# A change to a kernel

A Trainium2 kernel in raw Bass. Each change is traced through the code before it is run; then its result is given, and at the end why.

## The inputs

From the reference program:

~~~python
kernel_name = 'mk_cond_seq_d1_seqx_r8_de44b3'
~~~

The reference program's inputs, by name, type and shape:

~~~text
x: float32 [8, 128, 256]
pos_BxS: int32 [8, 128]
cond_2048: float32 [8, 256]
L0_cond_ln1_w: float32 [256]
L0_cond_ln1_tw: float32 [256, 256]
L0_cond_ln2_w: float32 [256]
L0_cond_ln2_tw: float32 [256, 256]
L0_cond_Wq: float32 [256, 256]
L0_cond_Wk: float32 [32, 256]
L0_cond_Wv: float32 [32, 256]
L0_cond_Wo: float32 [256, 256]
L0_cond_Wg: float32 [1024, 256]
L0_cond_Wu: float32 [1024, 256]
L0_cond_Wd: float32 [256, 1024]
~~~

## The kernel

This version passes the check below.

~~~python
from contextlib import ExitStack
import numpy as np
import concourse.bass as bass
from concourse import mybir
F32 = mybir.dt.float32
F32R = mybir.dt.float32r
I32 = mybir.dt.int32
ALU = mybir.AluOpType
ACT = mybir.ActivationFunctionType
AX = mybir.AxisListType
P = 128
B, S, D = 8, 128, 256
HEADS, HD = 8, 32
INTER = 1024
EPS = 1e-6
ROPE_BASE = 10000.0
T = B * S
KT = D // P
QKV = HEADS * HD + 2 * HD
NR = HEADS + 1
HALF = HD // 2
PAIRS = B // 2
HT = T // 2
HB = B // 2
IT = INTER // P
WIDE = 512
SCALE = float(np.float32(1.0) / np.sqrt(np.float32(HD)))
TWO_PI = 2.0 * np.pi
def _cut(x, bits):
    e = np.floor(np.log2(x)) - (bits - 1)
    return float(np.floor(x / 2.0 ** e) * 2.0 ** e)
PI_1 = _cut(TWO_PI, 9)
PI_2 = _cut(TWO_PI - PI_1, 9)
PI_3 = float(np.float32(TWO_PI - PI_1 - PI_2))
ROUND = 1.5 * 2.0 ** 23
COARSE = 256.0
PI_LOW = float(np.nextafter(np.float32(np.pi), np.float32(0)))
C_COND, C_LN1, C_LN2, C_FREQ = 0, KT * B, KT * B + KT, KT * B + 2 * KT
C_SMALL = C_FREQ + HALF
C_IDENT, C_MASK, C_SEL = 0, P, P + HEADS
C_CONST = C_SEL + 2 * P
CHUNKS = 1 + 3 * (IT // 2)
W_RING = 6
WARM_UPS = (9, 7, 2)
STACK = 3
KD = STACK * HD
QK_RING = 4
TAB_STEPS = 13
ACT_WEIGHTS = (1, 1, 0, 1, 1, 1, 0, 2)
POOL_WEIGHTS = (1, 1, 0, 1, 0, 0, 0, 0)
SIN_TABLE = "trig_and_small"
MROWS = 2 * 2 * HEADS
assert KD + MROWS == P
def block_program(nc, smalls, pos, x_t, tw1, tw2, wqkv, weights, consts, out_t):
    with ExitStack() as ctx:
        def sb(name, shape, dt=F32):
            return ctx.enter_context(nc.sbuf_tensor(name, shape, dt))
        def sem(name):
            return ctx.enter_context(nc.semaphore(name))
        small = sb("small", [P, C_SMALL])
        pos_i = sb("pos_i", [P, B], I32)
        const = sb("const", [P, C_CONST])
        x = sb("x", [P, KT, T])
        tw1_s = sb("tw1_s", [P, KT, D])
        tw2_s = sb("tw2_s", [P, KT, D])
        wqkv_s, wqkv_h, wqkv_l = (sb("wqkv_" + n, [P, KT, QKV], d) for n, d in (("s", F32), ("h", F32R), ("l", F32R)))
        w_s = sb("w_s", [P, W_RING, WIDE])
        w_h = sb("w_h", [P, CHUNKS, WIDE], F32R)
        w_l = sb("w_l", [P, CHUNKS, WIDE], F32R)
        ones = sb("ones", [P, P])
        eps = sb("eps", [P, 1])
        gain1 = sb("gain1", [P, KT, B])
        gain2 = sb("gain2", [P, KT, B])
        norm = sb("norm", [P, KT, HT])
        norm_h = sb("norm_h", [P, KT, T], F32R)
        norm_l = sb("norm_l", [P, KT, T], F32R)
        square = sb("square", [P, KT, HT])
        square_h, square_l = sb("square_h", [P, HT], F32R), sb("square_l", [P, HT], F32R)
        ones_r = sb("ones_r", [P, P], F32R)
        angle = sb("angle", [P, B, HALF])
        turns = sb("turns", [P, B, HALF])
        wrap = sb("wrap", [P, 2, B, HALF])
        trig = sb("trig", [P, 3, B, HALF])
        rms_ln = sb("rms_ln", [P, B])
        rstd1 = sb("rstd1", [P, B])
        by_cos = sb("by_cos", [P, NR, HD])
        by_sin = sb("by_sin", [P, NR, HD])
        turned = sb("turned", [P, 2, NR, HD])
        parts = sb("parts", [P, 2, NR, STACK, HD], F32R)
        v = sb("v", [P, B, HD])
        q_t = sb("q_t", [P, QK_RING, HEADS, S], F32R)
        k_t = sb("k_t", [P, QK_RING, S], F32R)
        top = sb("top", [P, 2, 2, HEADS])
        top_parts = sb("top_parts", [P, 2, 2, 2, HEADS], F32R)
        top_t = sb("top_t", [P, 2, S])
        prob = sb("prob", [P, 2, HEADS, S])
        sum_ln = sb("sum_ln", [P, KT * S])
        sum_inv = sb("sum_inv", [P, 2, KT * S])
        ctx_n = sb("ctx_n", [P, 2, KT, S])
        ctx_h = sb("ctx_h", [P, KT, T], F32R)
        ctx_l = sb("ctx_l", [P, KT, T], F32R)
        rstd2 = sb("rstd2", [P, HT])
        gate = sb("gate", [P, 2, WIDE])
        act = sb("act", [P, 2, WIDE])
        act_h = sb("act_h", [P, 3, WIDE], F32R)
        act_l = sb("act_l", [P, 3, WIDE], F32R)
        def bank(name):
            return ctx.enter_context(nc.psum_tensor(name, [P, WIDE], F32))
        a_ring = [bank(f"a_ring{i}") for i in range(2)]
        v_ring = [bank(f"v_ring{i}") for i in range(2)]
        s_ring = [bank(f"s_ring{i}") for i in range(2)]
        qkv_bank = bank("qkv_bank")
        pv_bank = bank("pv_bank")
        ld_small, ld_pos, ld_tw1, ld_tw2 = sem("ld_small"), sem("ld_pos"), sem("ld_tw1"), sem("ld_tw2")
        ld_x = [sem(f"ld_x{i}") for i in range(PAIRS)]
        ld_wqkv, ld_const = sem("ld_wqkv"), sem("ld_const")
        ld_w = [sem(f"ld_w{i}") for i in range(W_RING)]
        ones_ready, eps_ready, sel_ready = sem("ones_ready"), sem("eps_ready"), sem("sel_ready")
        onesr_ready = sem("onesr_ready")
        scale1_done, scale2_done, gain1_ready, gain2_ready = sem("scale1_done"), sem("scale2_done"), sem("gain1_ready"), sem("gain2_ready")
        tab_step = sem("tab_step")
        trig_ready, table_ready = sem("trig_ready"), sem("table_ready")
        sq_ready, ss_done, ln1_ready, rstd1_ready = sem("sq_ready"), sem("ss_done"), sem("ln1_ready"), sem("rstd1_ready")
        xg_ready, xh_ready, xl_ready = sem("xg_ready"), sem("xh_ready"), sem("xl_ready")
        xg_late_ready, xl_late_ready = sem("xg_late_ready"), sem("xl_late_ready")
        wqkvh_ready, wqkvl_ready = sem("wqkvh_ready"), sem("wqkvl_ready")
        wh_ready, wl_ready = sem("wh_ready"), sem("wl_ready")
        qkv_done, qkv_read = sem("qkv_done"), sem("qkv_read")
        rope_step = sem("rope_step")
        turned_ready, hi_ready, lo_ready = sem("turned_ready"), sem("hi_ready"), sem("lo_ready")
        lo0_ready = sem("lo0_ready")
        a_full, a_free = sem("a_full"), sem("a_free")
        v_full, v_free = sem("v_full"), sem("v_free")
        top_hi, top_ready, rows_ready, top_t_ready = sem("top_hi"), sem("top_ready"), sem("rows_ready"), sem("top_t_ready")
        s_full, s_free = sem("s_full"), sem("s_free")
        pv_done, sumln_ready, suminv_ready, ctxn_ready, ctxh_ready, ctxl_ready = (
            sem("pv_done"), sem("sumln_ready"), sem("suminv_ready"), sem("ctxn_ready"), sem("ctxh_ready"), sem("ctxl_ready"))
        wo1_done, x2_ready = sem("wo1_done"), sem("x2_ready")
        ctxl_last_ready = sem("ctxl_last_ready")
        sq2_ready, xg2_ready, rstd2_ready = sem("sq2_ready"), sem("xg2_ready"), sem("rstd2_ready")
        sq2sum_ready, sq2h_ready, sq2l_ready = sem("sq2sum_ready"), sem("sq2h_ready"), sem("sq2l_ready")
        h2_ready, h2h_ready, h2l_ready = sem("h2_ready"), sem("h2h_ready"), sem("h2l_ready")
        acth_ready, actl_ready = sem("acth_ready"), sem("actl_ready")
        down_done = sem("down_done")
        down0_done = sem("down0_done")
        y_ready, stored = sem("y_ready"), sem("stored")
        ident = const[:, C_IDENT:C_IDENT + P]
        def toks(b, n=1):
            return slice(b * S, (b + n) * S)
        def half(h):
            return slice(h * HT, (h + 1) * HT)
        def gate_chunk(i):
            return 1 + 3 * (i // 2)
        def qkv_of(b):
            return {1: s_ring[1], 2: s_ring[0]}.get(b, qkv_bank)
        def pv_of(b):
            return qkv_bank if b >= B - 3 and b % 2 else pv_bank
        A_ORDER, V_ORDER = [], []
        for s in range(B):
            A_ORDER += [("k", s), ("q", s, 0), ("q", s, 1)]
            if s % 2 == 0 and s >= 2:
                A_ORDER.append(("top", s // 2 - 1))
            V_ORDER += [("s1", s, 0), ("s1", s, 1)]
        A_ORDER += [("top", PAIRS - 1), ("ss", 0)]
        V_ORDER += [("wo", 0, 0), ("wo", 0, 1)]
        for h in range(2):
            for i in range(IT):
                A_ORDER.append(("g", h, i))
                V_ORDER.append(("u", h, i))
                if h == 0 and i == 4:
                    A_ORDER.append(("ss", 1))
        A_AT = {k: n for n, k in enumerate(A_ORDER)}
        V_AT = {k: n for n, k in enumerate(V_ORDER)}
        y_parts = [(0, half(0)), (1, half(0)), (0, half(1)), (1, toks(HB, 2)), (1, toks(HB + 2, 2))]
        block = ctx.enter_context(nc.Block())
        @block.sync
        def _(sp):
            sp.dma_start(small[:, :], smalls).then_inc(ld_small, 16)
            sp.dma_start(tw1_s[:, :, :], tw1.rearrange("(k p) n -> p k n", p=P)).then_inc(ld_tw1, 16)
            xd = x_t.rearrange("(k p) n -> p k n", p=P)
            for p in range(PAIRS):
                sp.dma_start(x[:, :, toks(2 * p, 2)], xd[:, :, toks(2 * p, 2)]).then_inc(ld_x[p], 16)
                if p == 0:
                    sp.dma_start(wqkv_s[:, :, :], wqkv.rearrange("(k p) n -> p k n", p=P)).then_inc(ld_wqkv, 16)
            sp.dma_start(const[:, :], consts).then_inc(ld_const, 16)
            sp.dma_start(tw2_s[:, :, :], tw2.rearrange("(k p) n -> p k n", p=P)).then_inc(ld_tw2, 16)
            for n in range(CHUNKS):
                if n >= W_RING:
                    sp.wait_ge(wl_ready, n - W_RING + 1)
                sp.dma_start(w_s[:, n % W_RING, :], weights[:, n, :]).then_inc(ld_w[n % W_RING], 16)
            od = out_t.rearrange("(k p) n -> p k n", p=P)
            for n, (m, cols) in enumerate(y_parts):
                sp.wait_ge(y_ready, n + 1)
                sp.dma_start(od[:, m, cols], x[:, m, cols]).then_inc(stored, 16)
            sp.wait_ge(stored, 16 * len(y_parts))
        @block.tensor
        def _(pe):
            def a_slot(key):
                n = A_AT[key]
                if n >= 2:
                    pe.wait_ge(a_free, n - 1)
                return a_ring[n % 2]
            def v_slot(key):
                n = V_AT[key]
                if n >= 2:
                    pe.wait_ge(v_free, n - 1)
                return v_ring[n % 2]
            def three_pass(dst, pairs, first=True, last=True):
                terms = [t for wh, wl, xh, xl in pairs for t in ((wh, xh), (wh, xl), (wl, xh))]
                for n, (w, d) in enumerate(terms):
                    mm = pe.matmul(dst, w, d, start=first and n == 0, stop=last and n == len(terms) - 1)
                return mm
            def scales(tw, ld, dst, done):
                pe.wait_ge(ld, 16)
                for m in range(KT):
                    for k in range(KT):
                        mm = pe.matmul(dst[:, m * B:(m + 1) * B], tw[:, k, m * P:(m + 1) * P],
                                       small[:, C_COND + k * B:C_COND + (k + 1) * B], start=k == 0, stop=k == KT - 1)
                mm.then_inc(done, 1)
            def project(b):
                pe.wait_ge(xh_ready, b // 2 + 1)
                if b < 2:
                    pe.wait_ge(xl_ready, 1)
                else:
                    pe.wait_ge(xl_late_ready, b // 2)
                if b >= 3:
                    pe.wait_ge(qkv_read, 1 if b == 3 else b)
                dst = qkv_of(b)[:, 0:QKV]
                terms = [t for k in range(KT) for t in (
                    (norm_h[:, k, toks(b)], wqkv_h[:, k, :]), (norm_l[:, k, toks(b)], wqkv_h[:, k, :]),
                    (norm_h[:, k, toks(b)], wqkv_l[:, k, :]))]
                for n, (w, d) in enumerate(terms):
                    mm = pe.matmul(dst, w, d, start=n == 0, stop=n == len(terms) - 1)
                mm.then_inc(qkv_done, 1)
            def turn_key(b):
                pe.wait_ge(hi_ready, 2 * (b + 1))
                if b == 0:
                    pe.wait_ge(lo0_ready, 2)
                else:
                    pe.wait_ge(lo_ready, 2 * b)
                dst = a_slot(("k", b))
                pe.transpose(dst[0:KD, 0:S], parts[:, b % 2, HEADS, :, :].rearrange("p a d -> p (a d)").bitcast(F32),
                             ident).then_inc(a_full, 1)
            def turn_queries(b, g):
                dst = a_slot(("q", b, g))
                for j in range(4):
                    mm = pe.transpose(dst[0:KD, j * S:(j + 1) * S],
                                      parts[:, b % 2, 4 * g + j, :, :].rearrange("p a d -> p (a d)").bitcast(F32), ident)
                mm.then_inc(a_full, 1)
            def scores(b, g):
                pe.wait_ge(a_free, A_AT[("q", b, g)] + 1)
                dst = v_slot(("s1", b, g))
                for j in range(4):
                    mm = pe.matmul(dst[:, j * S:(j + 1) * S], q_t[0:KD, b % QK_RING, 4 * g + j, :], k_t[0:KD, b % QK_RING, :],
                                   start=True, stop=True)
                mm.then_inc(v_full, 1)
            def turn_top(p):
                pe.wait_ge(top_ready, p + 1)
                dst = a_slot(("top", p))
                pe.matmul(dst[KD:P, 0:S], top_parts[:, p % 2, :, :, :].rearrange("p a b h -> p (a b h)").bitcast(F32),
                          ident, start=True, stop=True, tile_position=(0, KD)).then_inc(a_full, 1)
            def scores_t(b, g):
                pe.wait_ge(rows_ready, 2 * b + g + 1)
                n = 2 * b + g
                if n >= 2:
                    pe.wait_ge(s_free, n - 1)
                elif n == 0:
                    pe.wait_ge(qkv_read, 3)
                dst = s_ring[n % 2][:, :]
                heads = slice(4 * g, 4 * g + 4)
                pe.matmul(dst, k_t[:, b % QK_RING, :], q_t[:, b % QK_RING, heads, :].rearrange("p h t -> p (h t)"),
                          start=True, stop=True).then_inc(s_full, 1)
            def values(b):
                pe.wait_ge(s_free, 2 * b + 2)
                if b == B - 3:
                    pe.wait_ge(qkv_read, B)
                elif b >= 1:
                    pe.wait_ge(ctxn_ready, b if b < B - 3 else b - 1)
                for n, w in enumerate((v[:, b, :], ones[:, 0:HD])):
                    for t in range(KT):
                        for j in range(4):
                            at = n * KT * S + t * S
                            mm = pe.matmul(pv_of(b)[HD * j:HD * (j + 1), at:at + S], w, prob[:, b % 2, 4 * t + j, :],
                                           start=True, stop=True, tile_position=(0, HD * j))
                mm.then_inc(pv_done, 1)
            def out_project(h, m):
                pe.wait_ge(wl_ready, 1)
                pe.wait_ge(ctxh_ready, HB * (h + 1))
                pe.wait_ge(ctxl_ready, HB * (h + 1) - h)
                if h:
                    pe.wait_ge(ctxl_last_ready, 1)
                dst = pv_of(B - 2 + m) if h else v_slot(("wo", h, m))
                cols = [slice(k * D + m * P, k * D + (m + 1) * P) for k in range(KT)]
                three_pass(dst[:, :], [(w_h[:, 0, cols[k]], w_l[:, 0, cols[k]], ctx_h[:, k, half(h)], ctx_l[:, k, half(h)])
                                       for k in range(KT)]).then_inc(wo1_done if h else v_full, 1)
            def sum_squares():
                dst = a_slot(("ss", 0))
                for k in range(KT):
                    pe.wait_ge(sq2_ready, k + 1)
                    mm = pe.matmul(dst[:, :], ones[:, :], square[:, k, :], start=k == 0, stop=k == KT - 1)
                mm.then_inc(a_full, 1)
            def sum_squares_cut():
                pe.wait_ge(onesr_ready, 1)
                pe.wait_ge(sq2h_ready, 1)
                pe.wait_ge(sq2l_ready, 1)
                dst = a_slot(("ss", 1))
                pe.matmul(dst[:, :], ones_r[:, :], square_h[:, :], start=True, stop=False)
                pe.matmul(dst[:, :], ones_r[:, :], square_l[:, :], start=False, stop=True).then_inc(a_full, 1)
            def gate_up(h, i):
                pe.wait_ge(wl_ready, gate_chunk(i) + 2)
                for slot, key, n, full in ((a_slot, "g", gate_chunk(i), a_full), (v_slot, "u", gate_chunk(i) + 1, v_full)):
                    dst = slot((key, h, i))
                    cols = [slice(k * 2 * P + i % 2 * P, k * 2 * P + i % 2 * P + P) for k in range(KT)]
                    for k in range(KT):
                        if i == 0 and key == "g":
                            pe.wait_ge(h2h_ready, KT * h + k + 1)
                            pe.wait_ge(h2l_ready, KT * h + k + 1)
                        mm = three_pass(dst[:, :], [(w_h[:, n, cols[k]], w_l[:, n, cols[k]], norm_h[:, k, half(h)], norm_l[:, k, half(h)])],
                                        first=k == 0, last=k == KT - 1)
                    mm.then_inc(full, 1)
            def down(h, i):
                n = h * IT + i
                chunk = gate_chunk(i) + 2
                pe.wait_ge(wl_ready, chunk + 1)
                pe.wait_ge(actl_ready, n + 1)
                if i == 0 and h == 0:
                    pe.wait_ge(s_free, 2 * B)
                if i == 0 and h == 1:
                    pe.wait_ge(y_ready, KT)
                for m in range(KT):
                    r = slice(i % 2 * D + m * P, i % 2 * D + (m + 1) * P)
                    mm = three_pass(s_ring[m][:, :], [(w_h[:, chunk, r], w_l[:, chunk, r], act_h[:, n % 3, :], act_l[:, n % 3, :])],
                                    first=i == 0, last=i == IT - 1)
                    if m == 0 and i == IT - 1:
                        mm.then_inc(down0_done, 1)
                mm.then_inc(down_done, 1)
            def warm_up(n):
                for _ in range(n):
                    pe.matmul(s_ring[0][:, 0:P], ones[:, :], ones[:, :], start=True, stop=True)
            def first_squares(p):
                pe.wait_ge(sq_ready, p + 1)
                for b in range(2):
                    for k in range(KT):
                        mm = pe.matmul(pv_bank[:, 2 * p + b:2 * p + b + 1], square[:, k, toks(2 * (p % 2) + b)], ones[:, 0:1],
                                       start=k == 0, stop=k == KT - 1)
                mm.then_inc(ss_done, 1)
            pe.wait_ge(ones_ready, 1)
            warm_up(WARM_UPS[0])
            pe.wait_ge(ld_small, 16)
            scales(tw1_s, ld_tw1, v_ring[0], scale1_done)
            warm_up(WARM_UPS[1])
            pe.wait_ge(wqkvh_ready, 1)
            pe.wait_ge(wqkvl_ready, 1)
            project(0)
            first_squares(0)
            project(1)
            scales(tw2_s, ld_tw2, v_ring[1], scale2_done)
            first_squares(1)
            warm_up(WARM_UPS[2])
            pe.wait_ge(ld_const, 16)
            for s in range(B):
                turn_key(s)
                turn_queries(s, 0)
                if s == 3:
                    pe.wait_ge(sel_ready, QK_RING // 2)
                if s >= 3:
                    scores_t(s - 3, 0)
                turn_queries(s, 1)
                if s >= 3:
                    scores_t(s - 3, 1)
                if s % 2 == 0 and s >= 2:
                    turn_top(s // 2 - 1)
                if s == 0:
                    project(2)
                    first_squares(2)
                    pe.wait_ge(gain1_ready, KT)
                    pe.wait_ge(gain2_ready, KT)
                if s == 2:
                    first_squares(3)
                scores(s, 0)
                if s >= 3:
                    scores(s, 1)
                if 1 <= s < B - 2:
                    project(s + 2)
                if s == 3:
                    pe.wait_ge(ln1_ready, PAIRS)
                if s >= 3:
                    values(s - 3)
                else:
                    scores(s, 1)
            turn_top(PAIRS - 1)
            out_project(0, 0)
            scores_t(B - 3, 0)
            out_project(0, 1)
            scores_t(B - 3, 1)
            scores_t(B - 2, 0)
            sum_squares()
            scores_t(B - 2, 1)
            values(B - 3)
            values(B - 2)
            scores_t(B - 1, 0)
            scores_t(B - 1, 1)
            gate_up(0, 0)
            values(B - 1)
            gate_up(0, 1)
            out_project(1, 0)
            out_project(1, 1)
            for h in range(2):
                for i in range(IT):
                    if h == 1 or i >= 2:
                        gate_up(h, i)
                    if i >= 2:
                        down(h, i - 2)
                    if h == 0 and i == 4:
                        sum_squares_cut()
                down(h, IT - 2)
                down(h, IT - 1)
        @block.scalar
        def _(act_e):
            act_e.dma_start(pos_i[:, :], pos).then_inc(ld_pos, 16)
            def copy(dst, src):
                return nc.scalar.activation(dst, src, ACT.Copy)
            def cut_x(p):
                if p < 2:
                    act_e.wait_ge(xg_ready, p + 1)
                else:
                    act_e.wait_ge(xg_late_ready, p - 1)
                copy(norm_h[:, :, toks(2 * p, 2)], norm[:, :, toks(2 * (p % 2), 2)]).then_inc(xh_ready, 1)
            def square_x(p):
                act_e.wait_ge(ld_x[p], 16)
                if p >= 2:
                    act_e.wait_ge(ss_done, p - 1)
                nc.scalar.activation(square[:, :, toks(2 * (p % 2), 2)], x[:, :, toks(2 * p, 2)], ACT.Square).then_inc(sq_ready, 1)
            def cut_weight(n):
                act_e.wait_ge(ld_w[n % W_RING], 16 * (n // W_RING + 1))
                copy(w_h[:, n, :], w_s[:, n % W_RING, :]).then_inc(wh_ready, 1)
            def take(key):
                n = A_AT[key]
                act_e.wait_ge(a_full, n + 1)
                return a_ring[n % 2]
            def take_key(b):
                if b >= QK_RING:
                    act_e.wait_ge(s_full, 2 * (b - QK_RING) + 2)
                src = take(("k", b))
                copy(k_t[0:KD, b % QK_RING, :], src[0:KD, 0:S]).then_inc(a_free, 1)
            def take_queries(b, g):
                src = take(("q", b, g))
                copy(q_t[0:KD, b % QK_RING, 4 * g:4 * g + 4, :],
                     src[0:KD, :].rearrange("p (h t) -> p h t", h=4)).then_inc(a_free, 1)
            def take_top(p):
                src = take(("top", p))
                if p >= 2:
                    act_e.wait_ge(rows_ready, 4 * (p - 1))
                copy(top_t[KD:P, p % 2, :], src[KD:P, 0:S]).then_inc(a_free, 1)
            def exps(b, g):
                if b >= 2 and g == 0:
                    act_e.wait_ge(pv_done, b - 1)
                n = 2 * b + g
                act_e.wait_ge(s_full, n + 1)
                nc.scalar.activation(prob[:, b % 2, 4 * g:4 * g + 4, :], s_ring[n % 2][:, :].rearrange("p (h t) -> p h t", h=4),
                                     ACT.Exp, scale=SCALE).then_inc(s_free, 1)
            def log_sums(b):
                act_e.wait_ge(pv_done, b + 1)
                if b >= 1:
                    act_e.wait_ge(suminv_ready, b)
                nc.scalar.activation(sum_ln[:, :], pv_of(b)[:, KT * S:2 * KT * S], ACT.Ln).then_inc(sumln_ready, 1)
            def invert_sums(b):
                act_e.wait_ge(sumln_ready, b + 1)
                if b >= 2:
                    act_e.wait_ge(ctxn_ready, b - 1)
                nc.scalar.activation(sum_inv[:, b % 2, :], sum_ln[:, :], ACT.Exp, scale=-1.0).then_inc(suminv_ready, 1)
            def cut_ctx(b):
                act_e.wait_ge(ctxn_ready, b + 1)
                copy(ctx_h[:, :, toks(b)], ctx_n[:, b % 2, :, :]).then_inc(ctxh_ready, 1)
            def square_x2(h, m):
                if h:
                    act_e.wait_ge(a_full, A_AT[("ss", 0)] + 1)
                    act_e.wait_ge(x2_ready, m + 1)
                else:
                    act_e.wait_ge(ss_done, PAIRS)
                    act_e.wait_ge(v_free, V_AT[("wo", 0, m)] + 1)
                nc.scalar.activation(square[:, m, :], x[:, m, half(h)], ACT.Square).then_inc(sq2_ready, 1)
            def root2(h):
                src = take(("ss", h))
                if h:
                    act_e.wait_ge(h2_ready, KT * h)
                nc.scalar.activation(rstd2[:, :], src[:, :], ACT.Ln, scale=1.0 / D, bias=eps[:, 0:1]).then_inc(a_free, 1)
                act_e.wait_ge(a_free, A_AT[("ss", h)] + 1)
                nc.scalar.activation(rstd2[:, :], rstd2[:, :], ACT.Exp, scale=-0.5).then_inc(rstd2_ready, 1)
            def cut_h2(h):
                for k in range(KT):
                    act_e.wait_ge(h2_ready, KT * h + k + 1)
                    copy(norm_h[:, k, half(h)], norm[:, k, :]).then_inc(h2h_ready, 1)
            def silu(h, i):
                n = h * IT + i
                src = take(("g", h, i))
                if n >= 2:
                    act_e.wait_ge(v_free, V_AT[("u",) + divmod(n - 2, IT)] + 1)
                nc.scalar.activation(gate[:, n % 2, :], src[:, :], ACT.Silu).then_inc(a_free, 1)
            def root1(p):
                act_e.wait_ge(ss_done, p + 1)
                r = slice(2 * p, 2 * p + 2)
                nc.scalar.activation(rms_ln[:, r], pv_bank[:, r], ACT.Ln, scale=1.0 / D, bias=eps[:, 0:1]).then_inc(ln1_ready, 1)
                act_e.wait_ge(ln1_ready, p + 1)
                nc.scalar.activation(rstd1[:, r], rms_ln[:, r], ACT.Exp, scale=-0.5).then_inc(rstd1_ready, 1)
            def cut_weights(n):
                for i in range(n):
                    if chunk[0] < CHUNKS:
                        cut_weight(chunk[0])
                        chunk[0] += 1
            act_e.wait_ge(eps_ready, 1)
            nc.scalar.preload_act_table_set(SIN_TABLE)
            square_x(0)
            act_e.wait_ge(ld_wqkv, 16)
            copy(wqkv_h[:, :, :], wqkv_s[:, :, :]).then_inc(wqkvh_ready, 1)
            cut_x(0)
            act_e.wait_ge(tab_step, TAB_STEPS)
            nc.scalar.activation(trig[:, 0:2, :, :], wrap[:, :, :, :], ACT.Sin).then_inc(trig_ready, 1)
            nc.scalar.activation(trig[:, 2, :, :], wrap[:, 0, :, :], ACT.Sin, scale=-1.0).then_inc(trig_ready, 1)
            nc.scalar.preload_act_table_set("natural_log_exp_and_others")
            root1(0)
            square_x(1)
            cut_x(1)
            square_x(2)
            root1(1)
            chunk = [0]
            for s in range(B):
                if s >= 4:
                    log_sums(s - 4)
                take_key(s)
                if s >= 4:
                    invert_sums(s - 4)
                take_queries(s, 0)
                take_queries(s, 1)
                if s % 2 == 0 and s >= 2:
                    take_top(s // 2 - 1)
                if s >= 3:
                    exps(s - 3, 0)
                if s >= 3:
                    exps(s - 3, 1)
                if 4 <= s:
                    cut_ctx(s - 4)
                if s == 0:
                    root1(2)
                    cut_x(2)
                if s == 1:
                    square_x(3)
                    cut_x(3)
                    act_e.wait_ge(ld_const, 16)
                    for r in range(0, QK_RING, 2):
                        copy(k_t[KD:P, r:r + 2, :], const[KD:P, C_SEL:C_SEL + 2 * P].rearrange("p (b n) -> p b n", b=2)).then_inc(sel_ready, 1)
                if s == 2:
                    root1(3)
                cut_weights(ACT_WEIGHTS[s])
            log_sums(B - 4)
            invert_sums(B - 4)
            take_top(PAIRS - 1)
            exps(B - 3, 0)
            square_x2(0, 0)
            exps(B - 3, 1)
            square_x2(0, 1)
            exps(B - 2, 0)
            cut_ctx(B - 4)
            root2(0)
            exps(B - 2, 1)
            cut_h2(0)
            log_sums(B - 3)
            invert_sums(B - 3)
            exps(B - 1, 0)
            exps(B - 1, 1)
            cut_ctx(B - 3)
            log_sums(B - 2)
            invert_sums(B - 2)
            cut_ctx(B - 2)
            log_sums(B - 1)
            invert_sums(B - 1)
            cut_ctx(B - 1)
            for h in range(2):
                for i in range(IT):
                    silu(h, i)
                    if h == 0 and i < 3:
                        cut_weights(2)
                    if h == 0 and i == 2:
                        square_x2(1, 0)
                        square_x2(1, 1)
                        act_e.wait_ge(ones_ready, 1)
                        copy(ones_r[:, :], ones[:, :]).then_inc(onesr_ready, 1)
                        act_e.wait_ge(sq2sum_ready, 1)
                        copy(square_h[:, :], square[:, 0, :]).then_inc(sq2h_ready, 1)
                    if h == 0 and i == 4:
                        root2(1)
                        cut_h2(1)
        @block.vector
        def _(dve):
            ve = nc.vector
            table = [0]
            def tab(ins):
                table[0] += 1
                ins.then_inc(tab_step, 1)
                dve.wait_ge(tab_step, table[0])
            def count_turns(count_scale):
                tab(ve.tensor_scalar(turns[:, :, :], angle[:, :, :], count_scale, ROUND, ALU.mult, ALU.add))
                tab(ve.tensor_scalar(turns[:, :, :], turns[:, :, :], -ROUND, None, ALU.add))
            def take_turns(unit):
                for part in (PI_1, PI_2, PI_3):
                    tab(ve.scalar_tensor_tensor(out=angle[:, :, :], in0=turns[:, :, :], scalar=-part * unit,
                                                in1=angle[:, :, :], op0=ALU.mult, op1=ALU.add))
            def gain(scale, c_ln, dst, done, ready):
                dve.wait_ge(done, 1)
                for k in range(KT):
                    ve.tensor_scalar(dst[:, k, :], scale[:, k * B:(k + 1) * B], 1.0, small[:, c_ln + k:c_ln + k + 1],
                                     ALU.add, ALU.mult).then_inc(ready, 1)
            def gain_x(p):
                r = toks(2 * p, 2)
                dve.wait_ge(ld_x[p], 16)
                dve.wait_ge(gain1_ready, KT)
                ve.tensor_tensor(norm[:, :, toks(2 * (p % 2), 2)].rearrange("p k (b t) -> p k b t", b=2),
                                 x[:, :, r].rearrange("p k (b t) -> p k b t", b=2),
                                 gain1[:, :, 2 * p:2 * p + 2].unsqueeze(3).to_broadcast([P, KT, 2, S]),
                                 ALU.mult).then_inc(xg_ready, 1)
            def rest_x(p):
                r = toks(2 * p, 2)
                dve.wait_ge(xh_ready, p + 1)
                ve.tensor_tensor(norm_l[:, :, r], norm[:, :, toks(2 * (p % 2), 2)], norm_h[:, :, r].bitcast(F32), ALU.subtract).then_inc(xl_ready, 1)
            def rotate(b):
                s = b % 2
                dve.wait_ge(qkv_done, b + 1)
                if b >= 2:
                    if b >= 3:
                        dve.wait_ge(lo_ready, 2 * (b - 2))
                    dve.wait_ge(a_full, A_AT[("q", b - 2, 1)] + 1)
                bank_b = qkv_of(b)
                src = bank_b[:, 0:NR * HD].rearrange("p (h a d) -> p h a d", h=NR, a=2)
                if b == 0:
                    dve.wait_ge(trig_ready, 2)
                ve.tensor_tensor(by_cos[:, :, :].rearrange("p h (a d) -> p h a d", a=2), src,
                                 trig[:, 1, b, :].unsqueeze(1).unsqueeze(1).to_broadcast([P, NR, 2, HALF]),
                                 ALU.mult).then_inc(rope_step, 1)
                dve.wait_ge(rstd1_ready, b // 2 + 1)
                for a, sine in ((0, 2), (1, 0)):
                    ve.scalar_tensor_tensor(out=by_sin[:, :, :].rearrange("p h (a d) -> p h a d", a=2)[:, :, a, :], in0=src[:, :, 1 - a, :],
                                            scalar=rstd1[:, b:b + 1], in1=trig[:, sine, b, :].unsqueeze(1).to_broadcast([P, NR, HALF]),
                                            op0=ALU.mult, op1=ALU.mult).then_inc(rope_step, 1)
                ve.tensor_scalar(v[:, b, :], bank_b[:, NR * HD:QKV], rstd1[:, b:b + 1], None, ALU.mult).then_inc(qkv_read, 1)
                dve.wait_ge(rope_step, 3 * (b + 1))
                ve.scalar_tensor_tensor(out=turned[:, s, :, :], in0=by_cos[:, :, :], scalar=rstd1[:, b:b + 1], in1=by_sin[:, :, :],
                                        op0=ALU.mult, op1=ALU.add).then_inc(turned_ready, 1)
                dve.wait_ge(turned_ready, b + 1)
                ve.tensor_copy(parts[:, s, HEADS, 0:2, :],
                               turned[:, s, HEADS, :].unsqueeze(1).to_broadcast([P, 2, HD])).then_inc(hi_ready, 1)
                ve.tensor_copy(parts[:, s, 0:HEADS, 0:STACK:2, :],
                               turned[:, s, 0:HEADS, :].unsqueeze(2).to_broadcast([P, HEADS, 2, HD])).then_inc(hi_ready, 1)
            def rest_turned0():
                for n, (heads, lo) in enumerate(((slice(HEADS, NR), 2), (slice(0, HEADS), 1))):
                    dve.wait_ge(hi_ready, n + 1)
                    ve.tensor_tensor(parts[:, 0, heads, lo, :], turned[:, 0, heads, :],
                                     parts[:, 0, heads, 0, :].bitcast(F32), ALU.subtract).then_inc(lo0_ready, 1)
            def maxima(b, g):
                n = V_AT[("s1", b, g)]
                dve.wait_ge(v_full, n + 1)
                if g == 0 and b >= 4:
                    dve.wait_ge(top_ready, b // 2 - 1)
                ve.tensor_reduce(top[:, b // 2 % 2, b % 2, 4 * g:4 * g + 4],
                                 v_ring[n % 2][:, :].rearrange("p (h k) -> p h k", h=4), AX.X, ALU.max).then_inc(v_free, 1)
            def cut_top(p):
                dve.wait_ge(v_free, V_AT[("s1", 2 * p + 1, 1)] + 1)
                if p >= 2:
                    dve.wait_ge(a_full, A_AT[("top", p - 2)] + 1)
                ve.tensor_copy(top_parts[:, p % 2, 0, :, :], top[:, p % 2, :, :]).then_inc(top_hi, 1)
                dve.wait_ge(top_hi, p + 1)
                ve.tensor_tensor(top_parts[:, p % 2, 1, :, :], top[:, p % 2, :, :],
                                 top_parts[:, p % 2, 0, :, :].bitcast(F32), ALU.subtract).then_inc(top_ready, 1)
            def norm_ctx(b):
                dve.wait_ge(suminv_ready, b + 1)
                if b >= 2:
                    dve.wait_ge(ctxh_ready, b - 1)
                    dve.wait_ge(ctxl_ready, b - 1)
                ve.tensor_tensor(ctx_n[:, b % 2, :, :].rearrange("p k t -> p (k t)"), pv_of(b)[:, 0:KT * S],
                                 sum_inv[:, b % 2, :], ALU.mult).then_inc(ctxn_ready, 1)
            def residual1(h, m):
                if h:
                    dve.wait_ge(wo1_done, m + 1)
                    src, done = pv_of(B - 2 + m), x2_ready
                else:
                    n = V_AT[("wo", 0, m)]
                    dve.wait_ge(v_full, n + 1)
                    src, done = v_ring[n % 2], v_free
                ve.tensor_tensor(x[:, m, half(h)], src[:, :], x[:, m, half(h)], ALU.add).then_inc(done, 1)
            def scale_h2(h):
                dve.wait_ge(rstd2_ready, h + 1)
                for k in range(KT):
                    dve.wait_ge(xg2_ready, KT * h + k + 1)
                    ve.tensor_tensor(norm[:, k, :], norm[:, k, :], rstd2[:, :], ALU.mult).then_inc(h2_ready, 1)
            def rest_h2(h):
                for k in range(KT):
                    dve.wait_ge(h2h_ready, KT * h + k + 1)
                    ve.tensor_tensor(norm_l[:, k, half(h)], norm[:, k, :], norm_h[:, k, half(h)].bitcast(F32),
                                     ALU.subtract).then_inc(h2l_ready, 1)
            def activate(h, i):
                n = h * IT + i
                at = V_AT[("u", h, i)]
                dve.wait_ge(v_full, at + 1)
                dve.wait_ge(a_free, A_AT[("g", h, i)] + 1)
                if n >= 3:
                    dve.wait_ge(down_done, n - 2)
                ve.tensor_tensor(act[:, n % 2, :], v_ring[at % 2][:, :], gate[:, n % 2, :], ALU.mult).then_inc(v_free, 1)
                dve.wait_ge(v_free, at + 1)
                ve.tensor_copy(act_h[:, n % 3, :], act[:, n % 2, :]).then_inc(acth_ready, 1)
                dve.wait_ge(acth_ready, n + 1)
                ve.tensor_tensor(act_l[:, n % 3, :], act[:, n % 2, :], act_h[:, n % 3, :].bitcast(F32),
                                 ALU.subtract).then_inc(actl_ready, 1)
            def residual2(h):
                for m, cols in y_parts[:KT] if h == 0 else y_parts[KT:]:
                    if m == 0:
                        dve.wait_ge(down0_done, h + 1)
                    else:
                        dve.wait_ge(down_done, IT * (h + 1))
                    ve.tensor_tensor(x[:, m, cols], s_ring[m][:, cols.start - h * HT:cols.stop - h * HT], x[:, m, cols],
                                     ALU.add).then_inc(y_ready, 1)
            ve.memset(eps[:, :], EPS).then_inc(eps_ready, 1)
            dve.wait_ge(ld_pos, 16)
            dve.wait_ge(ld_small, 16)
            tab(ve.tensor_tensor(angle[:, :, :], pos_i[:, :].unsqueeze(2).to_broadcast([P, B, HALF]),
                                 small[:, C_FREQ:C_FREQ + HALF].unsqueeze(1).to_broadcast([P, B, HALF]), ALU.mult))
            count_turns(1.0 / (TWO_PI * COARSE))
            take_turns(COARSE)
            count_turns(1.0 / TWO_PI)
            take_turns(1.0)
            gain(v_ring[0], C_LN1, gain1, scale1_done, gain1_ready)
            gain_x(0)
            ve.tensor_scalar(turns[:, :, :], angle[:, :, :], float(np.pi / 2), -TWO_PI, ALU.is_gt, ALU.mult).then_inc(table_ready, 1)
            tab(ve.tensor_scalar(wrap[:, 0, :, :], angle[:, :, :], PI_LOW, -PI_LOW, ALU.min, ALU.max))
            dve.wait_ge(table_ready, 1)
            ve.scalar_tensor_tensor(out=angle[:, :, :], in0=angle[:, :, :], scalar=float(np.pi / 2), in1=turns[:, :, :],
                                    op0=ALU.add, op1=ALU.add).then_inc(table_ready, 1)
            dve.wait_ge(table_ready, 2)
            tab(ve.tensor_scalar(wrap[:, 1, :, :], angle[:, :, :], PI_LOW, -PI_LOW, ALU.min, ALU.max))
            assert table[0] == TAB_STEPS
            rest_x(0)
            gain_x(1)
            rotate(0)
            rest_turned0()
            gain(v_ring[1], C_LN2, gain2, scale2_done, gain2_ready)
            for s in range(B):
                if s + 1 < B and s != 1:
                    rotate(s + 1)
                if s >= 4:
                    norm_ctx(s - 4)
                if s == 0:
                    rotate(2)
                maxima(s, 0)
                maxima(s, 1)
                if s % 2:
                    cut_top(s // 2)
            norm_ctx(B - 4)
            residual1(0, 0)
            residual1(0, 1)
            scale_h2(0)
            rest_h2(0)
            norm_ctx(B - 3)
            norm_ctx(B - 2)
            norm_ctx(B - 1)
            dve.wait_ge(ctxh_ready, B)
            ve.tensor_tensor(ctx_l[:, :, toks(B - 1)], ctx_n[:, (B - 1) % 2, :, :], ctx_h[:, :, toks(B - 1)].bitcast(F32),
                             ALU.subtract).then_inc(ctxl_last_ready, 1)
            for h in range(2):
                for i in range(IT):
                    activate(h, i)
                    if h == 0 and i == 1:
                        residual1(1, 0)
                        residual1(1, 1)
                    if h == 0 and i == 4:
                        scale_h2(1)
                        rest_h2(1)
                residual2(h)
        @block.gpsimd
        def _(pool):
            gp = nc.gpsimd
            gp.memset(ones[:, :], 1.0).then_inc(ones_ready, 1)
            def rest_weight(n):
                pool.wait_ge(wh_ready, n + 1)
                gp.tensor_tensor(w_l[:, n, :], w_s[:, n % W_RING, :], w_h[:, n, :].bitcast(F32), ALU.subtract).then_inc(wl_ready, 1)
            def gain_x(p):
                r = toks(2 * p, 2)
                pool.wait_ge(ld_x[p], 16)
                pool.wait_ge(gain1_ready, KT)
                pool.wait_ge(xh_ready, p - 1)
                if p == 2:
                    pool.wait_ge(xl_ready, 1)
                else:
                    pool.wait_ge(xl_late_ready, 1)
                gp.tensor_tensor(norm[:, :, toks(2 * (p % 2), 2)].rearrange("p k (b t) -> p k b t", b=2),
                                 x[:, :, r].rearrange("p k (b t) -> p k b t", b=2),
                                 gain1[:, :, 2 * p:2 * p + 2].unsqueeze(3).to_broadcast([P, KT, 2, S]),
                                 ALU.mult).then_inc(xg_late_ready, 1)
            def rest_x(p):
                r = toks(2 * p, 2)
                pool.wait_ge(xh_ready, p + 1)
                gp.tensor_tensor(norm_l[:, :, r], norm[:, :, toks(2 * (p % 2), 2)], norm_h[:, :, r].bitcast(F32), ALU.subtract).then_inc(xl_late_ready, 1)
            def rest_turned(b):
                if b >= 2:
                    pool.wait_ge(a_full, A_AT[("q", b - 2, 1)] + 1)
                for n, (heads, lo) in enumerate(((slice(HEADS, NR), 2), (slice(0, HEADS), 1))):
                    pool.wait_ge(hi_ready, 2 * b + n + 1)
                    gp.tensor_tensor(parts[:, b % 2, heads, lo, :], turned[:, b % 2, heads, :],
                                     parts[:, b % 2, heads, 0, :].bitcast(F32), ALU.subtract).then_inc(lo_ready, 1)
            def spread_top(b, last):
                p = b // 2
                pool.wait_ge(*last)
                pool.wait_ge(a_free, A_AT[("top", p)] + 1)
                if b >= QK_RING:
                    pool.wait_ge(s_full, 2 * (b - QK_RING) + 2)
                for g in range(2):
                    heads = slice(4 * g, 4 * g + 4)
                    gp.tensor_tensor(q_t[KD:P, b % QK_RING, heads, :], top_t[KD:P, p % 2, :].unsqueeze(1).to_broadcast([MROWS, 4, S]),
                                     const[KD:P, C_MASK + 4 * g:C_MASK + 4 * g + 4].unsqueeze(2).to_broadcast([MROWS, 4, S]),
                                     ALU.mult).then_inc(rows_ready, 1)
                pool.wait_ge(rows_ready, 2 * b + 2)
            def rest_ctx(b):
                pool.wait_ge(ctxh_ready, b + 1)
                gp.tensor_tensor(ctx_l[:, :, toks(b)], ctx_n[:, b % 2, :, :], ctx_h[:, :, toks(b)].bitcast(F32),
                                 ALU.subtract).then_inc(ctxl_ready, 1)
            def gain_x2(h):
                if h:
                    pool.wait_ge(h2l_ready, KT)
                for k in range(KT):
                    if h:
                        pool.wait_ge(x2_ready, k + 1)
                    else:
                        pool.wait_ge(v_free, V_AT[("wo", 0, k)] + 1)
                    gp.tensor_tensor(norm[:, k, :].rearrange("p (b t) -> p b t", b=HB), x[:, k, half(h)].rearrange("p (b t) -> p b t", b=HB),
                                     gain2[:, k, HB * h:HB * (h + 1)].unsqueeze(2).to_broadcast([P, HB, S]),
                                     ALU.mult).then_inc(xg2_ready, 1)
            pool.wait_ge(wqkvh_ready, 1)
            gp.tensor_tensor(wqkv_l[:, :, :], wqkv_s[:, :, :], wqkv_h[:, :, :].bitcast(F32), ALU.subtract).then_inc(wqkvl_ready, 1)
            def add_squares2():
                pool.wait_ge(sq2_ready, 2 * KT)
                gp.tensor_tensor(square[:, 0, :], square[:, 0, :], square[:, 1, :], ALU.add).then_inc(sq2sum_ready, 1)
            def rest_squares2():
                pool.wait_ge(sq2h_ready, 1)
                gp.tensor_tensor(square_l[:, :], square[:, 0, :], square_h[:, :].bitcast(F32), ALU.subtract).then_inc(sq2l_ready, 1)
            gain_x(2)
            rest_x(1)
            gain_x(3)
            chunk = 0
            for s in range(B):
                if s == 2:
                    pool.wait_ge(ld_const, 16)
                if s == B - 1:
                    rest_ctx(s - 4)
                    last = (ctxl_ready, s - 3)
                if s + 1 < B:
                    rest_turned(s + 1)
                    last = (lo_ready, 2 * (s + 1))
                if s >= 2:
                    spread_top(s - 2, last)
                if s < 2:
                    rest_x(s + 2)
                if 4 <= s < B - 1:
                    rest_ctx(s - 4)
                    last = (ctxl_ready, s - 3)
                for _ in range(POOL_WEIGHTS[s]):
                    rest_weight(chunk)
                    chunk += 1
                    last = (wl_ready, chunk)
            spread_top(B - 2, last)
            pool.wait_ge(gain2_ready, KT)
            gain_x2(0)
            spread_top(B - 1, (xg2_ready, KT))
            for b in range(B - 4, B - 1):
                rest_ctx(b)
            for n in range(chunk, CHUNKS):
                rest_weight(n)
            add_squares2()
            gain_x2(1)
            rest_squares2()
def kernel(x, pos_BxS, cond_2048, L0_cond_ln1_w, L0_cond_ln1_tw, L0_cond_ln2_w, L0_cond_ln2_tw,
           L0_cond_Wq, L0_cond_Wk, L0_cond_Wv, L0_cond_Wo, L0_cond_Wg, L0_cond_Wu, L0_cond_Wd):
    import concourse.bacc as _bacc
    from concourse import mybir as _mybir
    from concourse.bass_utils import run_bass_kernel_spmd as _run
    def rows(a):
        a = np.asarray(a)
        return a.reshape(KT, P, -1).transpose(1, 0, 2).reshape(P, -1)
    def turned(a):
        return np.ascontiguousarray(np.asarray(a).T)
    freq = (np.float32(1.0) / np.float32(ROPE_BASE) ** (np.arange(0, HD, 2, dtype=np.float32) / np.float32(HD))).astype(np.float32)
    const = np.zeros((P, C_CONST), np.float32)
    const[:, C_IDENT:C_IDENT + P] = np.eye(P, dtype=np.float32)
    for r in range(MROWS):
        const[KD + r, C_MASK + r % HEADS] = -1.0
        b = r // HEADS % 2
        const[KD + r, C_SEL + b * P:C_SEL + (b + 1) * P] = 1.0
    w_gate, w_up, w_down = rows(turned(L0_cond_Wg)), rows(turned(L0_cond_Wu)), np.asarray(L0_cond_Wd).T
    chunks = [rows(turned(L0_cond_Wo))]
    for c in range(IT // 2):
        for w in (w_gate, w_up):
            chunks.append(w.reshape(P, KT, INTER)[:, :, 2 * P * c:2 * P * (c + 1)].reshape(P, WIDE))
        chunks.append(w_down[2 * P * c:2 * P * (c + 1)].reshape(2, P, D).transpose(1, 0, 2).reshape(P, WIDE))
    arrays = {
        "smalls": np.concatenate([rows(turned(cond_2048)), rows(np.asarray(L0_cond_ln1_w)[:, None]),
                                  rows(np.asarray(L0_cond_ln2_w)[:, None]), np.broadcast_to(freq, (P, HALF))], axis=1),
        "pos": turned(pos_BxS),
        "x_t": turned(np.asarray(x).reshape(T, D)),
        "tw1": turned(L0_cond_ln1_tw),
        "tw2": turned(L0_cond_ln2_tw),
        "wqkv": np.concatenate([turned(L0_cond_Wq), turned(L0_cond_Wk), turned(L0_cond_Wv)], axis=1),
        "weights": np.stack(chunks, axis=1),
        "consts": const,
    }
    nc = _bacc.Bacc("TRN2", target_bir_lowering=False, num_devices=1)
    feeds, args = {}, []
    for name, a in arrays.items():
        a = np.ascontiguousarray(a)
        feeds[f"in_{name}"] = a
        args.append(nc.dram_tensor(f"in_{name}", a.shape, _mybir.dt.from_np(a.dtype), kind="ExternalInput").ap())
    out = nc.dram_tensor("out_t", (D, T), _mybir.dt.float32, kind="ExternalOutput").ap()
    block_program(nc, *args, out)
    r = _run(nc, [feeds], core_ids=[0])
    return np.ascontiguousarray(np.asarray(r.results[0]["out_t"]).T).reshape(B, S, D)
~~~

## The check

Each version is built for the chip and then run in the instruction-level simulator with its race detector on. The run must end, and the outputs must be finite and agree with the reference within bounds. A version can fail by a data race, a semaphore race, a deadlock, NaN or inf, wrong values, a read of memory that it has not written, or a refusal by the build. The simulator fills memory that was never written with NaN and refuses most reads of bytes that still belong to an earlier tile.

## Change 1, to the kernel above

~~~diff
--- before.py
+++ after.py
@@ -46,7 +46,7 @@
 KD = STACK * HD
 QK_RING = 4
 TAB_STEPS = 13
-ACT_WEIGHTS = (1, 1, 0, 1, 1, 1, 0, 2)
+ACT_WEIGHTS = (1, 1, 0, 1, 1, 1, 0, 1)
 POOL_WEIGHTS = (1, 1, 0, 1, 0, 0, 0, 0)
 SIN_TABLE = "trig_and_small"
 MROWS = 2 * 2 * HEADS
~~~

### Trace

1. The diff has one hunk. `ACT_WEIGHTS` has its last entry lowered from 2 to 1. It sets how many times ScalarE runs `cut_weight` in trip s = 7 of its main loop. It touches `w_h` chunks, reads of the `w_s` ring, and the counts of `wh_ready`, with `wl_ready` downstream. No shape, bank or operand changes.

2. Count of chunks. `CHUNKS = 1 + 3 * (IT // 2)` with IT = 1024 // 128 = 8 gives 13, chunks 0 to 12. SP loads all 13; chunk 12 goes to `w_s` slot 0 after `sp.wait_ge(wl_ready, 7)`.

3. Count of cuts on ScalarE. `cut_weights(ACT_WEIGHTS[s])` now gives 1, 1, 0, 1, 1, 1, 0, 1, so 6 cuts, chunks 0 to 5. The old tuple gave 7. The only other call is `if h == 0 and i < 3: cut_weights(2)`, which adds 2 for i = 0, 1, 2: chunks 6 and 7, then 8 and 9, then 10 and 11. The total is 12, where the old total was 13. Does some later place cut chunk 12? `cut_weight` is called only inside `cut_weights`, and neither the h = 1 trips nor i ≥ 3 call it. So `wh_ready` ends at 12 and `w_h[:, 12, :]` is never written.

4. Count of residues on GpSimd. `POOL_WEIGHTS` sums to 3, so chunks 0 to 2 are done in the loop; then `for n in range(chunk, CHUNKS)` runs `rest_weight(n)` for n = 3 to 12. At n = 12 it executes `pool.wait_ge(wh_ready, 13)`. The only increment of `wh_ready` is the one in `cut_weight`, which reaches 12. That wait can never be met.

5. What sits behind it on the GpSimd queue? `add_squares2()`, `gain_x2(1)` and `rest_squares2()`. `add_squares2` is the only source of `sq2sum_ready`. ScalarE at h = 0, i = 2 issues `square_x2(1, 0)`, `square_x2(1, 1)`, the `ones_r` copy, and then `act_e.wait_ge(sq2sum_ready, 1)`. ScalarE stops there as well, having finished silu(0, 2).

6. TensorE progress. The indices in `A_ORDER` are: 24 key and query entries plus three tops give 27, top 3 is 27, ss0 is 28, g(0,0) to g(0,4) are 29 to 33, and ss1 is 34. For g(0,4), `a_slot` waits `a_free` ≥ 32, which silu(0,2) at index 31 supplies. Its weights need `wl_ready` ≥ gate_chunk(4) + 2 = 9, available since GpSimd reaches 12. `down(0, 2)` needs `wl_ready` ≥ 7 and `actl_ready` ≥ 3, both met. Next comes `sum_squares_cut()` with `pe.wait_ge(sq2h_ready, 1)`, whose increment lies after ScalarE's blocked wait. TensorE stops. Independently of this, `down(0, 6)` has chunk 10 + 2 = 12 and would want `wl_ready` ≥ 13.

7. VectorE progress. `activate(0, 3)` waits for `a_free` ≥ 33, the release by silu(0,3), which ScalarE never issues. `residual2(0)` is never reached, so SP blocks on `sp.wait_ge(y_ready, 1)`. All five queues are held, with no timer or other increment to free them.

8. Does the shifted timing open a race before the stop? Chunk 6 is now cut after silu(0,0) and not in trip 7. `cut_weight(6)` waits `ld_w[0]` ≥ 32, and its load into slot 0 waited for `wl_ready` ≥ 1, after both reads of chunk 0. Chunk 12's load increments `ld_w[0]` only after `wl_ready` ≥ 7, which follows cut 6, so the 32 cannot be met by the wrong DMA. Each DMA adds 16 in all, as the Trainium skill's page "DMA: Bandwidth & Descriptors" says of completion. The ring stays ordered.

9. Could the later cuts stall something earlier? `gate_up(0, 0)` and `gate_up(0, 1)` need `wl_ready` ≥ 3; `out_project` needs 1. Six cuts before the silu loop cover both. `gate_up(0, 2)` needs 6, exactly covered by chunks 0 to 5. `gate_up(0, 3)` is the same. No earlier block forms there.

10. Weighing: the missing thirteenth cut is certain on every schedule, being a plain count. No reader reaches the unwritten chunk 12, because `wl_ready` ≥ 13 guards it, so neither NaN nor an unwritten read precedes the stop. The forecast is a hang, first anchored at GpSimd's `wait_ge(wh_ready, 13)`.

Verdict before the run: it deadlocks (chance of passing: 1 in 100).

### Result

The version deadlocked.

~~~text
DeadlockException: Deadlock detected!
simulate(): machine quiescent with 8 timeline(s) still parked — deadlock:
  Core 0: PL is stuck at I-1909 (TensorTensor, kernel.py:782): wh_ready (Sem138) is 12 and must be >= 13. Everything found on this core that adds to it has run; ACT I-1308 (Activation, kernel.py:422) is the last in program order.
  Core 0: ACT is stuck at I-1318 (Activation, kernel.py:422): sq2sum_ready (Sem169) is 0 and must be >= 1. PL I-1911 (TensorTensor, kernel.py:838) would add 1, but comes 1 instruction after I-1909, where PL is stuck.
  Core 0: PE is stuck at I-778 (EventSemaphore, just before kernel.py:307): sq2h_ready (Sem170) is 0 and must be >= 1. ACT I-1318 (Activation, kernel.py:422) would add 1, but ACT is stuck at it.
  Core 0: SP is stuck at I-82 (DMACopy, kernel.py:194): y_ready (Sem179) is 0 and must be >= 1. DVE I-1692 (TensorTensor, kernel.py:718) would add 1, but comes 25 instructions after I-1644, where DVE is stuck; 4 more instructions would add to it.
  Core 0: DVE is stuck at I-1644 (EventSemaphore, just before kernel.py:706): a_free (Sem148) is 32 and must be >= 33. ACT I-1321 (Activation, kernel.py:499) would add 1, but comes 2 instructions after I-1318, where ACT is stuck; 13 more instructions would add to it.
~~~

## Trying a fix

Steps 3 to 5 of the trace found it: twelve cuts leave `wh_ready` at 12 against GpSimd's wait for 13, and `sq2sum_ready` stays 0 behind it. The thirteenth cut must precede ScalarE's wait on `sq2sum_ready` in trip i = 2; allowing `i < 4` would come too late.

~~~diff
--- before.py
+++ after.py
@@ -580,5 +580,5 @@
                     silu(h, i)
                     if h == 0 and i < 3:
-                        cut_weights(2)
+                        cut_weights(2 + i // 2)
                     if h == 0 and i == 2:
                         square_x2(1, 0)
~~~

The silu trips now cut 2, 2 and 3 chunks, so 6 + 7 = 13, with trip 7 still cutting one. Chunk 12 needs `ld_w[0]` at 48; its load needs `wl_ready` at 7, which chunk 6, cut after silu(0, 0), supplies. Nothing GpSimd needs for chunk 6 lies behind the new cut. The ring keeps its order, no space is added, and the trip-2 copies precede `square_x2(1, 0)`. A hidden second fault seems unlikely. Chance of passing: 96 in 100.

The patched version passed the check.

The pass confirms that 13 cuts, the last ahead of the `sq2sum_ready` wait, let every queue end, with no race found; the version was not run on a chip. The patch cures the fault; the only wait it adds is the extra cut's own, on `ld_w[0]`. It keeps the change's single cut in trip 7 and puts a third cut into silu trip i = 2. `cut_weights(3)` there would also total 13, since `if chunk[0] < CHUNKS:` stops the surplus.

## Why change 1 failed

The rule comes from the code: a wait above the total of all increments is never met, on any schedule. Before the change the tuple's 7 cuts and the silu trips' 6 made exactly `CHUNKS`, with none to spare. A chip would hang too (not run). The Trainium skill's page "Debugging Trainium Hangs" lists unsatisfiable semaphore waits among the usual causes of a hang.

The trace in hindsight. Steps 3 and 4 decided it, and both hold. The chain of waits in steps 5 to 7 agrees with the message. Recounting the index of g(0,3) as 32 and the `wl_ready` needs 3, 6, 7 and 9 confirms steps 6 and 9. The result bears out step 9's view that nothing blocks earlier. Step 10 is right that no reader reaches chunk 12, but the guard it names is only TensorE's; GpSimd's own read of `w_h[:, 12, :]` is held by `pool.wait_ge(wh_ready, 13)`. Step 5 also bounds the repair: the missing cut has to come before ScalarE's wait in trip i = 2, where the patched version places it. Step 8's ring order rests on the waits it quotes; neither run reported a race.

To carry over. When a per-trip work tuple is changed, add its sum to every other call that does the same work, and compare the total with the highest wait on the semaphore it feeds. Here the consumer loops to `CHUNKS`, while the producer's total depends on the tuple. When the missing work is put back, check also that it comes before any wait of its own queue that depends on it.
